# A change to a kernel

A Trainium2 kernel in raw Bass. Each change is traced through the code before it is run; then its result is given, and at the end why.

## The inputs

From the reference program:

~~~python
kernel_name = 'mk_cond_seq_d1_seqx_r2_4bd396'
~~~

The reference program's inputs, by name, type and shape:

~~~text
x: float32 [8, 1024, 512]
cond_1024: float32 [8, 512]
L0_cond_Wqkv: float32 [512, 1536]
L0_cond_Wproj: float32 [512, 512]
L0_cond_bproj: float32 [512]
L0_cond_W1: float32 [512, 2048]
L0_cond_b1: float32 [2048]
L0_cond_W2: float32 [2048, 512]
L0_cond_b2: float32 [512]
L0_cond_g1: float32 [512]
L0_cond_be1: float32 [512]
L0_cond_g2: float32 [512]
L0_cond_be2: float32 [512]
L0_cond_Wada: float32 [512, 3072]
L0_cond_bada: float32 [3072]
~~~

## The kernel

This version passes the check below. Parts that the changes do not touch are left out, as marked.

~~~python
from contextlib import ExitStack
import concourse.bass as bass
from concourse import mybir
ALU = mybir.AluOpType
ACT = mybir.ActivationFunctionType
AX_X = mybir.AxisListType.X
F32 = mybir.dt.float32
F32R = mybir.dt.float32r
BF16 = mybir.dt.bfloat16
P = 128
EPS = 1e-5
MASKED = -1e30
LOWEST = -3e38
GH = 4
HALF = 512
QUART = 256
NCH = 20
SLOTS = NCH // 2
BODY_STEPS = 2 * NCH
BODY_SLOTS = 2 * SLOTS
ERING = 8
SRING = 2
XB = 512
NXR = XB // P
AHEAD = 3
A_TURNS = 4
# ... lines 27 to 53 stand in the diff
LOAD_K0_AT, LOAD_Q0_AT = 2, 0
RA = 256
OUT_LAG = 3
ATT_AT, ATT_SPLIT_AT, BASE_AT = 0, 1, 4
INVERT_AT, INVERT_FIRST_AT = {5: (0,), 7: (1,), 14: (2,), 15: (3,)}, {6: (0,), 7: (1,), 14: (2,), 15: (3,)}
# ... lines 59 to 69 left out
PIECE_BODY = 13
# ... lines 71 to 73 left out
def score_chunks():
    out = []
    for quarter in reversed(range(4)):
        for kt in range(2 * quarter + 2):
            q0 = max(QUART * quarter, P * kt)
# ... lines 79 to 98 stand in the diff
OTHER_SLOTS = [i for i in range(SLOTS) if i not in DIAG_SLOTS]
SUM_GROUPS = {True: [(0, 1, 2), (3,), (4, 5)] + [(i,) for i in range(6, SLOTS)], False: [(i,) for i in range(SLOTS)]}
HALF_ADDED = [i for g in SUM_GROUPS[True] for i in g[1:]]
HALF_ADDS = len(HALF_ADDED)
def sum_place(h, i, with_a):
    groups = SUM_GROUPS[with_a]
    n = next(n for n, g in enumerate(groups) if i in g)
    last = groups[n - SRING][-1]
    return (h * len(groups) + n) % SRING, groups[n], last if n >= SRING else last - SLOTS
SUMS_END = {with_a: [g[-1] for g in groups] for with_a, groups in SUM_GROUPS.items()}
assert all({groups[-2][-1], groups[-1][-1]} <= set(DIAG_SLOTS) and groups[-1] == (9,) for groups in SUM_GROUPS.values())
LAST_SLOT = {CHUNKS[2 * i][0]: i for i in DIAG_SLOTS}
assert len(CHUNKS) == NCH and SLOTS % SRING == 0
assert sorted((qt, part) for chunks, _ in MAXES for qt, part, _, _ in chunks) == \
    [(qt, part) for qt in range(8) for part in range(1 + qt // 4)]
def item_at(s):
    for n, shares in enumerate(A_SHARES):
        if s < len(shares):
            return n, sum(shares[:s]), sum(shares[:s + 1])
        s -= len(shares)
    return None
def item_ended(s):
    at = item_at(s) if s >= 0 else None
    return at[0] if at and at[2] == A_MM and at[1] < A_MM else None
def mod_place(n, half):
    return (32 * (2 * n + half), 0, 0) if n < 2 else (32 * (n - 2), 1, 256 * half)
def wait(eng, sem, value):
    if isinstance(value, int) and value <= 0:
        return
    eng.wait_ge(sem, value)
def build(nc, x, cond, Wqkv, Wproj, bproj, W1, b1, W2, b2, g1, be1, g2, be2, Wada, bada, out):
    B, T, D = x.shape
    H, HD = 16, 32
    F = W1.shape[1]
    KT = D // P
# ... lines 134 to 138 left out
    NIT = B * IPB
    NU = NIT // 2
    NXB = ROWS // XB
    NA = ROWS // RA
    NR = RA // P
    KTN = T // P
# ... lines 145 to 148 left out
    v_dram = nc.dram_tensor("values", (ROWS, D), F32, kind="Internal").ap()
    o_dram = nc.dram_tensor("attended", (D, ROWS), F32, kind="Internal").ap()
    s_dram = nc.dram_tensor("sums", (H, ROWS), F32, kind="Internal").ap()
    mod_dram = nc.dram_tensor("modulation", (6, B, D), F32, kind="Internal").ap()
    with ExitStack() as keep:
        sems = {}
        def sem(name):
            if name not in sems:
                sems[name] = keep.enter_context(nc.semaphore(name))
            return sems[name]
        def sb(stack, name, shape, dt=F32):
            return stack.enter_context(nc.sbuf_tensor(name, shape, dt))
        def sb_full_low(stack, name, shape):
            with nc.sbuf_tensor(name + "_full", shape, F32) as full:
# ... lines 163 to 171 left out
        att = ExitStack()
# ... lines 173 to 177 left out
        qk_hl = sb(att, "qk_hl", [P, QK_RING, 2, XB])
        vout = sb(att, "vout", [P, V_RING, D])
        with nc.sbuf_tensor("wada", [P, 6, KT, D], F32) as wada:
# ... lines 181 to 191 left out
        qmx = sb(att, "qmx", [P, 2, T], F32R)
        kmx = sb(att, "kmx", [P, 2, T], F32R)
        kst = sb(att, "kst", [P, GH, T + QUART], F32R)
        o_sb = sb(att, "o_sb", [P, 2, HALF])
        mask_q = sb(att, "mask_q", [P, 1, 1, P])
        mask_b = sb(att, "mask_b", [P, 1, P], BF16)
        ident_b = sb(att, "ident_b", [P, P], BF16)
        sT = sb(att, "sT", [P, KT, B])
        stats = sb(att, "stats", [P, NXR, 6])
        aggr = sb(att, "aggr", [P, NXR, 2])
        rstd = sb(att, "rstd", [P, NXR])
        veps = sb(att, "veps", [P, NXR])
        ones = sb(att, "ones", [P, HD])
        mx = sb(att, "mx", [P, 2, GH, KTN])
        mxc = sb(att, "mxc", [P, 2, GH, KTN // 2])
        m_row = sb(att, "m_row", [GH * KTN, P], F32R)
        psS = psum(att, "psS", [P, GH, HALF])
        psT = psum(att, "psT", [P, 2, HALF])
        psA = psum(att, "psA", [P, 2, HALF])
        psO = psA[:, 0, :]
        att.close()
# ... lines 213 to 267 left out
        def mod_turned(n, k):
            at = mod_place(n, k // 2)[0]
# ... lines 270 to 278 left out
        def normalised(ia):
            return xn_first if isinstance(ia, int) and ia <= AHEAD else xin[:]
        def modulated(ia, k):
            return normalised(ia).rearrange("p r (k c) -> p k r c", k=KT)[:, k]
        def ended(u, s, with_a, after_a):
            if s >= 0:
# ... lines 285 to 294 stand in the diff
            return psT[:, 1, :] if not alone else psA[:, 0 if ia > 0 else k % 2, :]
        def key_cols(kt, par):
            c = P * kt + (T if kt < 2 and par else 0)
            return slice(c, c + P)
        block = keep.enter_context(nc.Block())
        @block.sync
        def _(sp):
# ... lines 302 to 304 left out
            def load_x(ia, r):
                if r == 0:
                    if isinstance(ia, int) and ia <= AHEAD + 1:
                        wait(sp, sem("xn_ready"), ia)
# ... lines 309 to 321 left out
            def store_gates():
                for n in (2, 5):
                    at, part, _ = mod_place(n, 0)
# ... lines 325 to 370 left out
                wait(sp, sem("max_formed"), u * (2 * NMX) + (ahead - 1) * NMX)
# ... lines 372 to 452 left out
                sp.wait_ge(sem("max_formed"), NIT * NMX)
# ... lines 454 to 474 left out
            def body(u, with_a, with_ln, after_a, pieces):
                last = isinstance(u, int) and u == NU - 1
                for s in range(BODY_STEPS):
# ... lines 478 to 486 left out
                    if r == LOAD_MAX_AT and not last:
                        load_max(u, h + 2)
                    if last and s == FIRST_LOAD_AT:
                        load_first()
                    if r == LOAD_V_AT and not ends:
                        load_v(u, h + 1)
                    if r in O_STORE_AT:
# ... lines 494 to 500 stand in the diff
                        load_x(u + AHEAD + 1, LOAD_X_AT.index(s))
                    if s in (1, 2, 3, 4) and s - 1 < pieces:
                        load_piece(u, s - 1)
                    if last and s == FIRST_GATES_AT:
                        load_first_gates()
                    if last and s == FIRST_RELOAD_AT:
                        load_attended(1)
                    if last and s == W2_EARLY_AT:
                        sp.wait_ge(sem("scores_ready"), (u * BODY_STEPS + NCH) * 2 + 4 * (LAST_SLOT[2] + 1))
# ... lines 510 to 519 left out
            sp.wait_ge(sem("pv_done"), NIT * SLOTS)
# ... lines 521 to 544 left out
        def _(pe):
# ... lines 546 to 574 left out
            def a_turn(ia, k, alone, exps=0):
                bank = turn_bank(ia, k, alone)
                if k == 0:
                    pe.wait_ge(sem("xn_ready"), ia + 1)
                if not alone:
                    pe.wait_ge(sem("exp_done"), exps)
                elif ia > 0 and k == 0:
                    pe.wait_ge(sem("a_copied"), (ia - 1) * A_ITEMS + TURN_AFTER_ALONE[0])
                elif ia > 0:
                    pe.wait_ge(sem("a_modulated"), ia * A_TURNS + k)
                elif k >= 2:
                    pe.wait_ge(sem("a_modulated"), k - 1)
                for r in range(NXR):
                    mm = pe.transpose(bank[:, r * P:(r + 1) * P], normalised(ia)[:, r, k * P:(k + 1) * P], ident[:])
                mm.then_inc(sem("a_turned"), 1)
            def a_item(ia, n, first, end, alone):
                bank = item_bank(n, alone)
                if first == 0:
# ... lines 593 to 596 left out
                    elif alone and n == 1:
                        pe.wait_ge(sem("a_copied"), ia * A_ITEMS)
                    elif alone and n <= TURN_AFTER_ALONE[0]:
                        pe.wait_ge(sem("a_copied"), ia * A_ITEMS + n - 1)
                    else:
                        pe.wait_ge(sem("a_copied"), ia * A_ITEMS + n)
                for q in range(first, end):
# ... lines 604 to 607 left out
                    if n < A_NQK:
                        m = n % 2 * IPB + n // 2
                        a, w = ((xm_h, wqkv_h), (xm_l, wqkv_h), (xm_h, wqkv_l))[q % 3]
                        mm = pe.matmul(psA[:, bank, :], w[:, k, m * P:(m + 1) * P], a[:, k, :], **ends)
                    else:
                        m = n - A_NQK
                        a, w = ((xm_h, wqkv_h), (xm_h, wqkv_l), (xm_l, wqkv_h))[q % 3]
                        mm = pe.matmul(psA[:, bank, :], a[:, k, m * P:(m + 1) * P], w[:, k, 2 * D:3 * D], **ends)
                    if n == A_ITEMS - 1 and q % 3 == 2 and k < KT - 1:
# ... lines 617 to 637 stand in the diff
                mm.then_inc(sem("max_formed"), 1)
            def max_turn(u, ahead):
                pe.wait_ge(sem("max_joined"), u * 2 + ahead + 1)
                pe.transpose(psS[0:GH * KTN, 0, 0:P], mxc[:].rearrange("p s h t -> p (s h t)"), ident[:])\
                  .then_inc(sem("max_turned"), 1)
            def scores(u, s, hp, with_a, with_ln):
                h, c = divmod(s, NCH)
                quarter, kt, q0, w = CHUNKS[c]
                if hp == 0 and kt == 0:
                    pe.wait_ge(q_loaded[quarter], (u * 2 + h + 1) * 32)
                    if quarter % 2 == 1:
                        pe.wait_ge(m_loaded[quarter // 2], (u * 2 + h + 1) * 16)
                if hp == 0 and kt % 2 == 0 and quarter == 3:
                    pe.wait_ge(k_loaded[kt // 2], (u * 2 + h + 1) * 32)
                first = 2 * s + hp
                wait(pe, sem("exp_done"), u * (2 * BODY_STEPS) + (first - 1 if with_a or first < 3 else first - 2))
                if with_ln and hp == 1 and s - 1 in TURN_AT:
                    pe.wait_ge(sem("a_modulated"), (u + AHEAD + 1) * A_TURNS + TURN_AT.index(s - 1) + 1)
                bank = score_bank(s, hp, with_a)
                for d in range(2):
                    hd = 2 * hp + d
                    mm = pe.matmul(bank[:, d, 0:w], kst[0:97, hd, key_cols(kt, h)], qst[0:97, q0 // HALF, hd, q0 % HALF:q0 % HALF + w],
                                   start=True, stop=True, skip_group_check=True)
                mm.then_inc(sem("scores_ready"), 1)
            def added_sums(u, t, with_a):
                h, i = divmod(t, SLOTS)
                place, slots, _ = sum_place(h, i, with_a)
                pe.wait_ge(sem("added"), (u * 2 + h) * SLOTS + i + 1)
                past(pe, "pe")
                for hd in range(GH):
                    mm = pe.matmul(psO[HD * hd:HD * (hd + 1), QUART:2 * QUART], ones[:],
                                   es[:, place, hd, :], start=False, stop=True,
                                   skip_group_check=True)
                mm.then_inc(sem("summed"), len(slots))
            def values(u, t):
                if t < 0:
                    u, t = u - 1, t + BODY_SLOTS
                h, i = divmod(t, SLOTS)
                it = u * 2 + h
                if i == 0:
                    pe.wait_ge(v_loaded[h], (u + 1) * 16)
                if CHUNKS[2 * i][1] == 0:
                    wait(pe, sem("o_copied"), it * 4 + 3 - CHUNKS[2 * i][0])
                if i in DIAG_SLOTS:
                    pe.wait_ge(sem("masked"), it * len(DIAG) + 2 * DIAG_SLOTS.index(i) + 2)
                else:
                    pe.wait_ge(sem("exp_done"), (u * BODY_STEPS + 2 * t + 2) * 2)
                past(pe, "pe")
                for d in range(2):
                    quarter, kt, q0, w = CHUNKS[2 * i + d]
                    c = q0 - QUART * quarter
                    for hd in range(GH):
                        mm = pe.matmul(psO[HD * hd:HD * (hd + 1), c:c + w], vst[:, h, kt, HD * hd:HD * (hd + 1)],
                                       e[:, (2 * t + d) % ERING, hd, 0:w], start=(kt == 0), stop=True,
                                       skip_group_check=True)
                if i not in DIAG_SLOTS:
                    mm.then_inc(sem("pv_done"), 1)
            def diagonal_sums(u, t):
                if t < 0:
                    u, t = u - 1, t + BODY_SLOTS
                with_a = u < NU - AHEAD
                h, i = divmod(t, SLOTS)
                it = u * 2 + h
                if i in DIAG_SLOTS:
                    place, slots, _ = sum_place(h, i, with_a)
                    first = 0 if len(slots) > 1 else P
                    if first:
                        for hd in range(GH):
                            pe.matmul(psO[HD * hd:HD * (hd + 1), QUART:QUART + P], ones[:],
                                      e[:, 2 * t % ERING, hd, 0:P], start=False, stop=True, skip_group_check=True)
                    pe.wait_ge(sem("added"), it * SLOTS + i + 1)
                    past(pe, "pe")
                    for hd in range(GH):
                        mm = pe.matmul(psO[HD * hd:HD * (hd + 1), QUART + first:2 * QUART], ones[:],
                                       es[:, place, hd, 0:QUART - first], start=False, stop=True, skip_group_check=True)
                        if hd == 0 and len(slots) > 1:
                            mm.then_inc(sem("summed"), len(slots) - 1)
                    mm.then_inc(sem("pv_done"), 1)
            def project(u, par, r):
# ... lines 717 to 720 left out
                wait(pe, sem("gated"), NR * (u - 1) + r + 1 if not isinstance(u, int) or u > 0 else 0)
                n = 0
                for k in range(KT):
                    for a, w in ((a_h, wp_h), (a_h, wp_l), (a_l, wp_h)):
                        mm = pe.matmul(psP[:, r, :], a[par][:, k, r * P:(r + 1) * P], w[:, k, :],
# ... lines 726 to 769 stand in the diff
                a_turn(0, k, True)
            for ia in range(AHEAD):
                for n in range(A_ITEMS):
                    if ia == 0 and n < 2:
                        pe.wait_ge(sem("wqkv_lo"), n + 1)
                    if ia == 0 and n == A_NQK:
                        pe.wait_ge(sem("wqkv_lo_pool"), KT)
                    a_item(ia, n, 0, A_MM, True)
                    if (ia, n) == (0, MOD_FORM_AT):
                        modulation(2, 6)
# ... lines 780 to 802 stand in the diff
                if isinstance(u, int) and u == 0 and m == 0:
                    pe.wait_ge(sem("exp_done"), NU * BODY_STEPS * 2)
                if isinstance(u, int) and u == 0 and m == 2:
                    pe.wait_ge(sem("o_copied"), 4 * NIT)
                wait(pe, sem("gelu_done"), u * FT + m - 3)
                n = 0
                for k in range(KT):
                    for w, a in ((w1_h, a_h), (w1_h, a_l), (w1_l, a_h)):
                        mm = pe.matmul(psH[:, m % 4, 0:RA], w[:, k, m * P:(m + 1) * P], a[par][:, k, :],
                                       start=(n == 0), stop=(n == 3 * KT - 1))
                        n += 1
                mm.then_inc(sem("hidden_ready"), 1)
            def mlp_rows(u, m, r):
                if m == 0:
                    wait(pe, sem("gated2"), 2 * u - 1 + r if not isinstance(u, int) or u > 0 else 0)
                for n, (a, w) in enumerate(((h_h, w2_h), (h_h, w2_l), (h_l, w2_h))):
                    mm = pe.matmul(psY[:, r, :], a[:, m % 4, r * P:(r + 1) * P], w[:, w2_at(m), :],
# ... lines 820 to 822 left out
            def mlp_out(u, m):
# ... lines 824 to 826 left out
                for r in range(NR):
                    mm = mlp_rows(u, m, r)
                mm.then_inc(sem("mlp_done"), 1)
            def rows(u, par, prepare):
# ... lines 831 to 851 left out
            for m, r in LAST_OUT:
                pe.wait_ge(sem("h_lo"), (NA - 1) * FT + m + 1)
                mm = mlp_rows(NA - 1, m, r)
# ... lines 855 to 857 left out
        def _(act):
            def load_bada(n, half):
                at, part, c = mod_place(n, half or 0)
# ... lines 861 to 880 left out
            def a_copy(ia, n, alone):
                if n < A_NQK:
                    wait(act, qk_stored[n % QK_RING], (ia * (A_NQK // QK_RING) + n // QK_RING) * 16)
                    dst, src = qk_hl[:, n % QK_RING, LOW[n % 2]], psA[:, item_bank(n, alone), :]
                else:
                    m = n - A_NQK
                    wait(act, v_stored[m % V_RING], (ia * (A_NV // V_RING) + m // V_RING) * 16)
# ... lines 888 to 893 stand in the diff
                if s % 2 == 0:
                    wait(act, sem("pv_done"), u * BODY_SLOTS + s // 2 - 2)
                    wait(act, sem("added"), u * BODY_SLOTS + s // 2 - 3)
                for hp in range(2):
                    act.wait_ge(sem("scores_ready"), (u * BODY_STEPS + s) * 2 + hp + 1)
                    act.activation(e[:, s % ERING, 2 * hp:2 * hp + 2, 0:w], score_bank(s, hp, with_a)[:, :, 0:w],
                                   ACT.Exp, scale=SCALE).then_inc(sem("exp_done"), 1)
            def o_copy(u, it, n):
                i = u * 2 + it
                wait(act, o_stored[n % 2], i * 64 + n // 2 * 32)
                act.wait_ge(sem("pv_done"), i * SLOTS + LAST_SLOT[3 - n] + 1)
                act.activation(o_sb[:, n % 2, :], psO, ACT.Copy).then_inc(sem("o_copied"), 1)
            def piece_high(u, q):
                n = (u - PIECE_BODY) * 4 + q
                act.wait_ge(sem(f"w1p_loaded{q}"), (u - PIECE_BODY + 1) * 16)
                act.activation(wa_h[:, bass.ds(n, 1)], wa[:, bass.ds(n, 1)], ACT.Copy)\
                   .then_inc(sem("w1p_hi"), 1)
            def v_store(ia, n):
                m = n - A_NQK
                act.wait_ge(sem("a_copied"), ia * A_ITEMS + n + 1)
                past(act, "act")
                act.dma_start(v_dram[bass.ds(ia * XB + m * P, P)], vout[:, m]).then_inc(v_stored[m], 16)
            def place_max(u, ahead, half):
                wait(act, sem("scores_ready"),
# ... lines 918 to 930 left out
            def w2_high(n):
                if n == 0:
                    act.wait_ge(sem("pv_done"), NIT * SLOTS - 2)
                    act.wait_ge(sem("added"), NIT * SLOTS - 2)
                if n == W2_EARLY:
                    act.wait_ge(sem("added"), NIT * SLOTS)
                act.wait_ge(sem(f"w2_loaded{n}"), 16)
                act.activation(w2_piece(w2_h, n), w2_piece(w2_full, n), ACT.Copy).then_inc(sem("w2_hi"), 1)
            def body(u, with_a, with_ln, after_a, pieces):
                last = isinstance(u, int) and u == NU - 1
                for s in range(BODY_STEPS):
                    h, r = divmod(s, NCH)
                    if r in O_COPY_AT:
                        back, n = O_COPY_AT[r]
                        if not (isinstance(u, int) and u == 0 and h < back):
                            o_copy(u, h - back, n)
                    exps(u, s, with_a)
                    item = ended(u, s - 1, with_a, after_a)
                    if item and item[1] >= A_NQK:
                        v_store(*item)
                    if r in PLACE_AT and not (last and h + PLACE_AT[r][0] == 2):
# ... lines 952 to 957 stand in the diff
                        piece_high(u, PIECE_AT[s])
                    if last and s == FIRST_MODULATE_AT:
                        act.wait_ge(sem("small_loaded"), 5 * 16)
                        modulate2(0, 0)
            def wqkv_high(c):
# ... lines 963 to 972 stand in the diff
                a_modulate(0, k, True)
            for c in (1, 2):
                wqkv_high(c)
            for ia in range(AHEAD):
# ... lines 977 to 983 stand in the diff
                        a_modulate(ia + 1, TURN_AFTER_ALONE.index(n), True)
                    if (ia, n) == PLACE_ALONE_AT:
                        place_max(0, 0, 1)
                v_store(ia, A_ITEMS - 1)
            act.wait_ge(sem("masks_ready"), 1)
            act.activation(mask_b[:], mask_q[:, 0], ACT.Copy).then_inc(sem("products_ready"), 1)
            act.wait_ge(sem("ident_ready"), 1)
            act.activation(ident_b[:], ident[:], ACT.Copy).then_inc(sem("products_ready"), 1)
# ... lines 992 to 1002 left out
            def gelu(u, m):
                wait(act, sem("mlp_done"), u * FT + m - 3)
# ... lines 1005 to 1007 left out
            def rows(u, par, prepare):
# ... lines 1009 to 1022 left out
        def _(dve):
            dve.memset(mx[:], LOWEST).then_inc(sem("mx_set"), 1)
# ... lines 1025 to 1078 left out
            def a_split(ia, k):
                dve.wait_ge(sem("a_modulated"), ia * A_TURNS + k + 1)
                if not (isinstance(ia, int) and ia == 0):
                    past(dve, "dve")
                    if k < KT - 1:
                        dve.wait_ge(sem("xm_freed"), (ia - 1) * (KT - 1) + k + 1)
                    else:
                        dve.wait_ge(sem("a_formed"), ia * A_ITEMS)
                high, low = (t[:, k].rearrange("p (r c) -> p r c", c=P) for t in (xm_h, xm_l))
# ... lines 1088 to 1112 stand in the diff
                dve.wait_ge(sem("max_reduced"), i * NMX + NMX)
                first, second = (mx[:, part].rearrange("p h (s t) -> p s h t", s=2) for part in range(2))
                dve.tensor_tensor(mxc[:], first, second, ALU.max).then_inc(sem("max_joined"), 1)
            def max_row(u, ahead):
                i = u * 2 + ahead
                for s in range(2):
                    wait(dve, m_loaded[s], i * 16)
                dve.wait_ge(sem("max_turned"), i + 1)
                dve.tensor_copy(m_row[:], psS[0:GH * KTN, 0, 0:P]).then_inc(sem("m_turned"), 1)
            def body(u, with_a, with_ln, after_a):
                last = isinstance(u, int) and u == NU - 1
                for s in range(BODY_STEPS):
                    h, r = divmod(s, NCH)
                    if r == JOIN_AT and not (last and h == 1):
# ... lines 1127 to 1143 stand in the diff
                        ln_aggregate(u + AHEAD + 1)
                    if with_ln and s in LN_NORM_AT:
                        normalise(u + AHEAD + 1, LN_NORM_AT.index(s))
# ... lines 1147 to 1150 left out
            for k in range(KT):
                a_split(0, k)
            wqkv_low(1)
            dve.wait_ge(sem("mx_set"), 1)
            dve.wait_ge(sem("masks_ready"), 1)
# ... lines 1156 to 1162 stand in the diff
                    if n == 3 and ia < AHEAD - 1:
                        layer_norm(ia + 1)
                    if (ia, n) == (0, MOD_FORM_AT + 1):
# ... lines 1166 to 1329 left out
        def _(pool):
# ... lines 1331 to 1350 left out
                    pool.wait_ge(sem("qk_hi"), ia * A_NQK + n + 1)
# ... lines 1352 to 1372 left out
            def add(u, t, with_a):
                h, i = divmod(t, SLOTS)
                place, slots, last = sum_place(h, i, with_a)
                first, second, to = e[:, 2 * t % ERING], e[:, (2 * t + 1) % ERING], es[:, place]
                if i in DIAG_SLOTS:
                    pool.wait_ge(sem("masked"), (u * 2 + h) * len(DIAG) + 2 * DIAG_SLOTS.index(i) + 2)
                    first, second, to = first[:, :, P:QUART], second[:, :, 0:P], to[:, :, 0:P]
                else:
                    pool.wait_ge(sem("exp_done"), (u * BODY_STEPS + 2 * t + 2) * 2)
                if i != slots[0]:
                    pool.wait_ge(sem("half_added"), (u * 2 + h) * HALF_ADDS + HALF_ADDED.index(i) + 1)
                    if i in DIAG_SLOTS:
                        to = es[:, place, :, P:QUART]
                    pool.tensor_tensor(to, to, second, ALU.add).then_inc(sem("added"), 1)
                    return
                if last % SLOTS in DIAG_SLOTS:
                    wait(pool, sem("pv_done"), u * BODY_SLOTS + h * SLOTS + last + 1)
                else:
                    wait(pool, sem("summed"), (u * 2 + h) * len(OTHER_SLOTS) + OTHER_SLOTS.index(last) + 1)
                past(pool, "pool")
                pool.tensor_tensor(to, first, second, ALU.add).then_inc(sem("added"), 1)
# ... lines 1394 to 1402 left out
            def body(u, with_a, with_ln, after_a, pieces):
                for s in range(BODY_STEPS):
                    mask(u, s)
                    if s % 2 == 0:
# ... lines 1407 to 1413 stand in the diff
                        a_rstd(u + AHEAD + 1)
                    if isinstance(u, int) and u == NU - 1 and s == FIRST_RSTD_AT:
                        rstd_2(0)
                    for part in range(2):
                        q = PIECE_AT.get(s - PIECE_LOW_LAG - 2 * part)
                        if q is not None and q < pieces:
                            piece_low(u, q, part)
# ... lines 1421 to 1445 left out
            def rows(u, prepare):
# ... lines 1447 to 1482 left out
~~~

## The check

Each version is built for the chip and then run in the instruction-level simulator with its race detector on. The run must end, and the outputs must be finite and agree with the reference within bounds. A version can fail by a data race, a semaphore race, a deadlock, NaN or inf, wrong values, a read of memory that it has not written, or a refusal by the build. The simulator fills memory that was never written with NaN and refuses most reads of bytes that still belong to an earlier tile.

## Change 1, to the kernel above

~~~diff
--- before.py
+++ after.py
@@ -27,27 +27,34 @@
 A_NQK, A_NV = 8, 4
 A_ITEMS = A_NQK + A_NV
 A_MM = 12
-A_SHARES = ((6, 0, 6), (2, 8, 2), (6, 0, 6), (1, 5, 1, 5), (2, 8, 2), (5, 1, 5, 1)) * 2
+A_SHARES = ((6, 6), (3, 3, 3, 3), (3, 3, 3, 3), (3, 3, 3, 3), (6, 6), (3, 3, 3, 3),
+            (6, 6), (3, 3, 3, 3), (5, 3, 2, 2), (5, 3, 2, 2), (6, 6), (5, 3, 2, 2))
 A_STORE_LAG = 2
-LATE_END, HIGH_LATE, LOW_LATE, STORE_LATE = 5, 2, 3, 4
 Q, K = 0, 1
 HIGH = (1, 0)
 LOW = (0, 1)
 QK_RING = 4
 V_RING = 4
-TURN_AT, TURN_PRODUCTS = (23, 29, 33, 35), (2, 3, 2, 3)
+TURN_AT, TURN_PRODUCTS = (25, 29, 33, 35), 3
 TURN_AFTER_ALONE = (7, 8, 9, 10)
-SPLIT_AT, SPLIT_LAST_AT = {37: 0, 38: 1, 39: 2}, 0
+SPLIT_AT, SPLIT_LAST_AT = {37: 0, 38: 1, 39: 2}, 39
 LOAD_X_AT = (2, 3, 4, 5)
 LN_STATS_AT, LN_AGGR_AT, LN_NORM_AT = (8, 10, 12, 14), 15, (17, 18, 19, 20)
-MAX_AT = {1: (1, 3), 3: (1, 4), 5: (1, 5), 7: (1, 6), 9: (1, 7), 11: (1, 8)} | {15: (2, 0), 17: (2, 1), 19: (2, 2)}
-MAX_ALONE_AT = {(1, 5): (0, 0), (1, 6): (0, 1), (1, 7): (0, 2), (1, 8): (0, 3), (1, 9): (0, 4), (2, 0): (0, 5),
-                (2, 1): (0, 6), (2, 3): (0, 7), (2, 4): (0, 8), (2, 7): (1, 0), (2, 8): (1, 1), (2, 9): (1, 2)}
+VISITS = {1: (-1,), 5: (0, 1), 9: (2, 3), 13: (4, 5), 15: (6,), 19: (7, 8)}
+SUMS_AT = {9: 2, 15: 5, 19: 7}
+MAX_AT = {True: {13: (2, (0, 1), (2,)), 15: (2, (3, 4), (5,)), 19: (2, (6, 7), (8,)),
+                 1: (1, (9, 10), (11,)), 5: (1, (12, 13), (14,)), 9: (1, (15, 16), (17,))},
+          False: {13: (2, (0, 1), ()), 15: (2, (2, 3), ()), 17: (2, (4, 5), ()), 19: (2, (6, 7), ()),
+                  1: (1, (8, 9), ()), 3: (1, (10, 11), ()), 5: (1, (12, 13), ()), 7: (1, (14, 15), ()),
+                  9: (1, (16, 17), ())}}
+MAX_ALONE_AT = {(1, 5): (0, (0, 1)), (1, 6): (0, (2, 3)), (1, 7): (0, (4, 5)), (1, 8): (0, (6, 7)), (1, 9): (0, (8, 9)),
+                (2, 0): (0, (10, 11)), (2, 1): (0, (12, 13)), (2, 3): (0, (14, 15)), (2, 4): (0, (16, 17)),
+                (2, 7): (1, (0, 1)), (2, 8): (1, (2, 3)), (2, 9): (1, (4, 5)), (2, 10): (1, (6, 7)), (2, 11): (1, (8,))}
 TURN_ALONE_AT, PLACE_ALONE_AT = (2, 6), (2, 8)
 MOD_FORM_AT, MOD_TURN_AT = 7, 9
-JOIN_AT, MAX_TURN_AT = 12, 14
+JOIN_AT, MAX_TURN_AT = 10, 12
 PLACE_AT = {15: (1, 1), 1: (0, 0)}
-LOAD_MAX_AT, LOAD_V_AT = 9, 12
+LOAD_MAX_AT, LOAD_V_AT = 7, 12
 O_COPY_AT = {10: (0, 0), 16: (0, 1), 0: (1, 2), 2: (1, 3)}
 O_STORE_AT = {11: (0, 0), 17: (0, 1), 1: (1, 2), 3: (1, 3)}
 LOAD_QK_AT = {8: 3, 14: 2, 18: 1}
@@ -79,20 +86,26 @@
             out.append((quarter, kt, q0, QUART * (quarter + 1) - q0))
     return out
 MAXES = (
+    (((3, 0, 0, 512),), slice(3, 4)),
     (((4, 0, 0, 512),), None),
+    (((0, 0, 0, 128), (2, 0, 0, 384)), slice(0, 4, 3)),
+    (((7, 1, 512, 512),), slice(3, 4)),
     (((5, 0, 0, 512),), None),
+    (((4, 1, 512, 128), (6, 1, 512, 384)), slice(0, 4, 3)),
     (((6, 0, 0, 512),), None),
-    (((0, 0, 0, 128), (2, 0, 0, 384)), slice(0, 4, 3)),
+    (((7, 0, 0, 512),), None),
     (((1, 0, 0, 256), (5, 1, 512, 256)), slice(1, 4, 2)),
-    (((7, 1, 512, 512),), slice(3, 4)),
-    (((3, 0, 0, 512),), slice(3, 4)),
-    (((4, 1, 512, 128), (6, 1, 512, 384)), slice(0, 4, 3)),
-    (((7, 0, 0, 512),), None),
 )
-NMX = len(MAXES)
-MASKED_PIECES = [n for n, (_, diag) in enumerate(MAXES) if diag is not None]
+PAIRS = GH // 2
+NMX = PAIRS * len(MAXES)
+MASKED_CHUNKS = [n for n in range(NMX) if MAXES[n // PAIRS][1] is not None]
 def placed(chunks):
     return [(*chunk, sum(c[3] for c in chunks[:n])) for n, chunk in enumerate(chunks)]
+def max_chunks(u, h, r, with_a):
+    d, first, behind = MAX_AT[with_a].get(r, (0, (), ()))
+    if isinstance(u, int) and not with_a and (u, h, r) == (PIECE_BODY, 0, 1):
+        first = first[1:]
+    return d, first, behind
 CHUNKS = score_chunks()
 DIAG = [c for c, (_, kt, q0, _) in enumerate(CHUNKS) if q0 == P * kt]
 DIAG_SLOTS = [i for i in range(SLOTS) if 2 * i in DIAG]
@@ -285,10 +298,6 @@
                 return (u + AHEAD, item_ended(s)) if with_a and item_ended(s) is not None else None
             return (u - 1 + AHEAD, item_ended(s + BODY_STEPS)) if after_a and item_ended(s + BODY_STEPS) is not None \
                 else None
-        def formed(u, s, lag, late, with_a, after_a):
-            if (s - late) % NCH == LATE_END:
-                return ended(u, s - late, with_a, after_a)
-            return ended(u, s - lag, with_a, after_a) if (s - lag) % NCH != LATE_END else None
         def item_bank(n, alone):
             return n % 2 if alone and n <= TURN_AFTER_ALONE[0] else 1
         def turn_bank(ia, k, alone):
@@ -494,7 +503,7 @@
                         back, n = O_STORE_AT[r]
                         if not (isinstance(u, int) and u == 0 and h < back):
                             o_store(u, h - back, n)
-                    item = formed(u, s, A_STORE_LAG, STORE_LATE, with_a, after_a)
+                    item = ended(u, s - A_STORE_LAG, with_a, after_a)
                     if item and item[1] < A_NQK:
                         a_store(*item)
                     if with_ln and s in LOAD_X_AT:
@@ -617,21 +626,22 @@
                         mm.then_inc(sem("xm_freed"), 1)
                 if end == A_MM and first < A_MM:
                     mm.then_inc(sem("a_formed"), 1)
-            def max_item(u, ahead, n, masks):
+            def max_chunk(u, ahead, n, masks):
                 i = u * 2 + ahead
                 if n == 0:
                     pe.wait_ge(max_loaded[ahead % 2], (u + ahead // 2 + 1) * 32)
                     wait(pe, sem("m_turned"), i)
-                wait(pe, sem("max_reduced"), i * NMX + n)
-                for qt, part, k0, w, col in placed(MAXES[n][0]):
-                    for h in range(GH):
+                wait(pe, sem("max_reduced"), i * NMX + n - 1)
+                chunks, diag = MAXES[n // PAIRS]
+                pair = range(2 * (n % PAIRS), 2 * (n % PAIRS) + 2)
+                for qt, _, k0, w, col in placed(chunks):
+                    for h in pair:
                         rows = slice(HD * h, HD * (h + 1))
                         mm = pe.matmul(psS[:, h, col:col + w], qmx[rows, ahead % 2, qt * P:(qt + 1) * P],
                                        kmx[rows, ahead % 2, k0:k0 + w], start=True, stop=True,
                                        skip_group_check=True)
-                chunks, diag = MAXES[n]
                 if masks and diag is not None:
-                    for h in range(GH):
+                    for h in pair:
                         at = psS[:, h].rearrange("p (j c) -> p j c", c=P)[:, diag]
                         mm = pe.matmul(at, ident_b[:], mask_b[:].to_broadcast([P, len(chunks) if diag.step else 1, P]),
                                        start=False, stop=True, skip_group_check=True)
@@ -726,44 +736,54 @@
                                        start=(n == 0), stop=(n == 3 * KT - 1))
                         n += 1
                 mm.then_inc(sem("projected"), 1)
-            def body(u, with_a, with_ln):
-                last = isinstance(u, int) and u == NU - 1
+            def body(u, with_ln):
                 for s in range(BODY_STEPS):
                     h, r = divmod(s, NCH)
-                    slot = s % 2 == 1 and not (u == 0 and s == 1)
-                    between = s % 2 == 1 and not with_a
-                    piece = MAX_AT.get(r)
-                    if piece and last and h + piece[0] >= 2:
-                        piece = None
-                    sums = slot and s // 2 >= 2 and (s // 2 - 2) % SLOTS in [i for i in SUMS_END[with_a] if i not in DIAG_SLOTS]
-                    at = item_at(s) if with_a else None
-                    late = s % 2 == 1 and at is not None and at[1] == 0
-                    if at and with_ln and s - 1 in TURN_AT:
-                        sooner = at[1] + TURN_PRODUCTS[TURN_AT.index(s - 1)]
-                        a_item(u + AHEAD, at[0], at[1], sooner, False)
-                        at = (at[0], sooner, at[2])
-                    scores(u, s, 0, with_a, with_ln)
-                    if between and piece:
-                        max_item(u, h + piece[0], piece[1], True)
-                    elif between and sums:
-                        added_sums(u, s // 2 - 2, with_a)
-                    scores(u, s, 1, with_a, with_ln)
-                    if at and not late:
-                        a_item(u + AHEAD, *at, False)
+                    n, first, end = item_at(s)
+                    if with_ln and s - 1 in TURN_AT:
+                        a_item(u + AHEAD, n, first, first + TURN_PRODUCTS, False)
+                        first += TURN_PRODUCTS
+                    scores(u, s, 0, True, with_ln)
+                    scores(u, s, 1, True, with_ln)
+                    a_item(u + AHEAD, n, first, end, False)
+                    if r == MAX_TURN_AT:
+                        max_turn(u, h + 1)
+                    if r not in VISITS:
+                        continue
+                    d, ahead, behind = max_chunks(u, h, r, True)
+                    for chunk in ahead:
+                        max_chunk(u, h + d, chunk, False)
+                    for i in VISITS[r] if u > 0 or s > 1 else ():
+                        values(u, h * SLOTS + i)
+                        if r in SUMS_AT and i == VISITS[r][0]:
+                            added_sums(u, h * SLOTS + SUMS_AT[r], True)
+                        diagonal_sums(u, h * SLOTS + i)
+                    for chunk in behind:
+                        max_chunk(u, h + d, chunk, False)
+                    if with_ln and s in TURN_AT:
+                        a_turn(u + AHEAD + 1, TURN_AT.index(s), False, (u * BODY_STEPS + s + 1) * 2)
+            def body_alone(u):
+                last = u == NU - 1
+                for s in range(BODY_STEPS):
+                    h, r = divmod(s, NCH)
+                    d, chunks, _ = max_chunks(u, h, r, False)
+                    if last and h + d >= 2:
+                        chunks = ()
+                    sums = s % 2 == 1 and s // 2 >= 2 and (s // 2 - 2) % SLOTS in \
+                        [i for i in SUMS_END[False] if i not in DIAG_SLOTS]
+                    scores(u, s, 0, False, False)
+                    for chunk in chunks:
+                        max_chunk(u, h + d, chunk, True)
+                    if sums and not chunks:
+                        added_sums(u, s // 2 - 2, False)
+                    scores(u, s, 1, False, False)
                     if r == MAX_TURN_AT and not (last and h == 1):
                         max_turn(u, h + 1)
-                    if piece and not between:
-                        max_item(u, h + piece[0], piece[1], not with_a)
-                    if slot:
-                        t = s // 2
-                        if sums and (piece or not between):
-                            added_sums(u, t - 2, with_a)
-                        values(u, t - 1)
-                        diagonal_sums(u, t - 1)
-                    if with_ln and s in TURN_AT:
-                        a_turn(u + AHEAD + 1, TURN_AT.index(s), False, (u * BODY_STEPS + s + 1) * 2)
-                    if late:
-                        a_item(u + AHEAD, *at, False)
+                    if s % 2 == 1:
+                        if sums and chunks:
+                            added_sums(u, s // 2 - 2, False)
+                        values(u, s // 2 - 1)
+                        diagonal_sums(u, s // 2 - 1)
                     if last and s in FIRST_PROJECT_AT:
                         project(0, 0, FIRST_PROJECT_AT.index(s))
             for k in range(A_TURNS):
@@ -780,23 +800,23 @@
                     if (ia, n) == (0, MOD_TURN_AT):
                         mod_turn(3, 4, 8)
                     if (ia, n) in MAX_ALONE_AT:
-                        ahead, piece = MAX_ALONE_AT[ia, n]
-                        if (ahead, piece) == (0, 0):
+                        ahead, chunks = MAX_ALONE_AT[ia, n]
+                        if ahead == chunks[0] == 0:
                             pe.wait_ge(sem("coef_ready"), 2 * KT)
-                        max_item(0, ahead, piece, False)
+                        for chunk in chunks:
+                            max_chunk(0, ahead, chunk, False)
                     if (ia, n) == TURN_ALONE_AT:
                         max_turn(0, 0)
                     if n in TURN_AFTER_ALONE:
                         a_turn(ia + 1, TURN_AFTER_ALONE.index(n), True)
             pe.wait_ge(sem("kst_set"), 1)
             pe.wait_ge(sem("ones_set"), 1)
-            body(0, True, True)
-            for u in range(1, NU - AHEAD - 1):
-                body(u, True, True)
-            body(NU - AHEAD - 1, True, False)
+            for u in range(NU - AHEAD - 1):
+                body(u, True)
+            body(NU - AHEAD - 1, False)
             pe.wait_ge(sem("products_ready"), 2)
             for u in range(NU - AHEAD, NU):
-                body(u, False, False)
+                body_alone(u)
             def hidden(u, par, m):
                 if m == 0:
                     pe.wait_ge(sem("rows_lo"), u + 1)
@@ -888,6 +908,10 @@
                     dst, src = vout[:, m % V_RING], psA[:, item_bank(n, alone), :]
                 act.wait_ge(sem("a_formed"), ia * A_ITEMS + n + 1)
                 act.activation(dst, src, ACT.Copy).then_inc(sem("a_copied"), 1)
+            def a_high(ia, n):
+                act.wait_ge(sem("a_copied"), ia * A_ITEMS + n + 1)
+                act.activation(qk_hl[:, n % QK_RING, HIGH[n % 2]].bitcast(F32R), qk_hl[:, n % QK_RING, LOW[n % 2]],
+                               ACT.Copy).then_inc(sem("qk_hi"), 1)
             def exps(u, s, with_a):
                 c = s % NCH
                 w = CHUNKS[c][3]
@@ -952,6 +976,8 @@
                         place_max(u, h + PLACE_AT[r][0], PLACE_AT[r][1])
                     if with_a and item_ended(s) is not None:
                         a_copy(u + AHEAD, item_ended(s), False)
+                        if item_ended(s) < A_NQK:
+                            a_high(u + AHEAD, item_ended(s))
                     if with_ln and s in TURN_AT:
                         a_modulate(u + AHEAD + 1, TURN_AT.index(s), False)
                     if s in PIECE_AT and PIECE_AT[s] < pieces:
@@ -963,10 +989,6 @@
                 act.wait_ge(sem(f"wqkv_loaded{c}"), 16)
                 cols = slice(c * D, (c + 1) * D)
                 act.activation(wqkv_h[:, :, cols], wqkv[:, :, cols], ACT.Copy).then_inc(sem("wqkv_hi"), 1)
-            def a_high_alone(ia, n):
-                act.wait_ge(sem("a_copied"), ia * A_ITEMS + n + 1)
-                act.activation(qk_hl[:, n % QK_RING, HIGH[n % 2]].bitcast(F32R), qk_hl[:, n % QK_RING, LOW[n % 2]],
-                               ACT.Copy).then_inc(sem("qk_hi"), 1)
             wqkv_high(0)
             act.wait_ge(sem("coef_ready"), KT)
             for k in range(A_TURNS):
@@ -977,7 +999,7 @@
                 for n in range(A_ITEMS):
                     a_copy(ia, n, True)
                     if n < A_NQK:
-                        a_high_alone(ia, n)
+                        a_high(ia, n)
                     if n > A_NQK:
                         v_store(ia, n - 1)
                     if n in TURN_AFTER_ALONE:
@@ -1088,25 +1110,20 @@
                 dve.tensor_copy(high, modulated(ia, k)).then_inc(sem("xm_hi"), 1)
                 dve.wait_ge(sem("xm_hi"), ia * KT + k + 1)
                 dve.tensor_tensor(low, modulated(ia, k), high.bitcast(F32), ALU.subtract).then_inc(sem("xm_lo"), 1)
-            def a_high(ia, n):
-                if n < A_NQK:
-                    dve.wait_ge(sem("a_copied"), ia * A_ITEMS + n + 1)
-                    full = qk_hl[:, n % QK_RING, LOW[n % 2]]
-                    dve.tensor_tensor(qk_hl[:, n % QK_RING, HIGH[n % 2]].bitcast(F32R), full, full, ALU.max)\
-                       .then_inc(sem("qk_hi"), 1)
-            def max_item(u, ahead, n, masks):
+            def max_chunk(u, ahead, n, masks):
                 i = u * 2 + ahead
-                chunks, diag = MAXES[n]
+                chunks, diag = MAXES[n // PAIRS]
+                pair = slice(2 * (n % PAIRS), 2 * (n % PAIRS) + 2)
                 if n == 0:
                     wait(dve, sem("max_joined"), i)
                 dve.wait_ge(sem("max_formed"), i * NMX + n + 1)
                 if masks and diag is not None:
-                    at = psS[:].rearrange("p h (j c) -> p h j c", c=P)[:, :, diag]
-                    dve.tensor_tensor(at, at, mask_q[:].to_broadcast([P, GH, len(chunks), P]), ALU.add)\
+                    at = psS[:, pair].rearrange("p h (j c) -> p h j c", c=P)[:, :, diag]
+                    dve.tensor_tensor(at, at, mask_q[:].to_broadcast([P, 2, len(chunks) if diag.step else 1, P]), ALU.add)\
                        .then_inc(sem("max_masked"), 1)
-                    dve.wait_ge(sem("max_masked"), i * len(MASKED_PIECES) + MASKED_PIECES.index(n) + 1)
+                    dve.wait_ge(sem("max_masked"), i * len(MASKED_CHUNKS) + MASKED_CHUNKS.index(n) + 1)
                 for qt, part, _, w, col in placed(chunks):
-                    reduce = dve.tensor_reduce(mx[:, part, :, qt], psS[:, :, col:col + w], AX_X, ALU.max)
+                    reduce = dve.tensor_reduce(mx[:, part, pair, qt], psS[:, pair, col:col + w], AX_X, ALU.max)
                 reduce.then_inc(sem("max_reduced"), 1)
             def max_join(u, ahead):
                 i = u * 2 + ahead
@@ -1127,17 +1144,17 @@
                         max_join(u, h + 1)
                     if r == MAX_TURN_AT and not (last and h == 1):
                         max_row(u, h + 1)
-                    if with_a and s == SPLIT_LAST_AT and not (isinstance(u, int) and u == 0):
-                        a_split(u + AHEAD, KT - 1)
                     if with_ln and s in SPLIT_AT:
                         a_split(u + AHEAD + 1, SPLIT_AT[s])
-                    if r in MAX_AT:
-                        d, n = MAX_AT[r]
-                        if not (last and h + d >= 2):
-                            max_item(u, h + d, n, with_a)
-                    item = formed(u, s, 1, HIGH_LATE, with_a, after_a)
-                    if item:
-                        a_high(*item)
+                    d, first, behind = max_chunks(u, h, r, with_a)
+                    if last and h + d >= 2:
+                        first = behind = ()
+                    for n in first:
+                        max_chunk(u, h + d, n, with_a)
+                    if with_ln and s == SPLIT_LAST_AT:
+                        a_split(u + AHEAD + 1, KT - 1)
+                    for n in behind:
+                        max_chunk(u, h + d, n, with_a)
                     if with_ln and s in LN_STATS_AT:
                         ln_stats(u + AHEAD + 1, LN_STATS_AT.index(s))
                     if with_ln and s == LN_AGGR_AT:
@@ -1156,7 +1173,8 @@
             for ia in range(AHEAD):
                 for n in range(A_ITEMS):
                     if (ia, n) in MAX_ALONE_AT:
-                        max_item(0, *MAX_ALONE_AT[ia, n], True)
+                        for chunk in MAX_ALONE_AT[ia, n][1]:
+                            max_chunk(0, MAX_ALONE_AT[ia, n][0], chunk, True)
                     if (ia, n) == TURN_ALONE_AT:
                         max_join(0, 0)
                         max_row(0, 0)
@@ -1407,7 +1425,7 @@
                         half_add(u, s // 2, with_a)
                     else:
                         add(u, s // 2, with_a)
-                    item = formed(u, s, 1, LOW_LATE, with_a, after_a)
+                    item = ended(u, s - 1, with_a, after_a)
                     if item:
                         a_low(*item)
                     if with_ln and s == LN_AGGR_AT:
~~~

### Trace

**1. Hunks in diff order.**
- Constants: new `A_SHARES`, `TURN_AT` (23→25), `TURN_PRODUCTS` 3, `SPLIT_LAST_AT` 39, `VISITS`, `SUMS_AT`, `MAX_AT` by phase, `MAX_ALONE_AT` with chunk tuples, `JOIN_AT` 10, `MAX_TURN_AT` 12, `LOAD_MAX_AT` 7.
- `MAXES` is reordered; `NMX = PAIRS * len(MAXES)`; `max_chunks` is added.
- `formed` is replaced by `ended` in sync and pool.
- PE: `max_chunk` fills two banks of `psS`; `body` visits values in groups; `body_alone` is new.
- ACT: `a_high` moves here from DVE, incrementing `qk_hi`.
- DVE: `max_chunk` reduces a pair; the last split moves to s=39.

**2. Are the pieces complete?** `MAXES` has nine entries: 3; 4; 0+2; 7.1; 5; 4.1+6.1; 6; 7.0; 1+5.1. That is 12 (qt, part) pairs, as the assert wants (4 + 4·2). NMX is 18. The diagonals: tile 3 and 7.1 at column block 3; 0+2 and 4.1+6.1 at blocks 0 and 3; 1+5.1 at blocks 1 and 3. The slices travel with their entries, so they match.

**3. Does each item get chunks 0..17 once, in order?** The prologue gives item 0 chunks 0..17 by (2,4), and item 1 chunks 0..8 by (2,11). Body 0, h=0, r=1,5,9 gives 9..17 of item 1. At r=13,15,19 item h+2 gets 0..8, and the next half continues with d=1 at 9. The alone phase splits at 8: its r=1 is (8,9). At the seam body 12 has done 0..8, and `first = first[1:]` at (13,0,1) leaves (9,). PE passes integers there. DVE's call of body 13 is left out. In the last body both engines drop h+d ≥ 2. The total is NIT·18, which the `max_formed` wait uses.

**4. `psS` reuse.** `wait(pe, sem("max_reduced"), i * NMX + n - 1)`: for n=5, chunks 0..3 are reduced, and chunk 3 was the last in banks 2,3. For n=1 the wait is i·18, so old chunk 17 is out. For n=0 it is i·18−1, covering chunk 16, and bank 0 also holds the turned maxima. `wait(pe, sem("m_turned"), i)` covers that: `max_turn` for item 2u+h+1 at r=12 yields m_turned 2u+h+2 = i at r=13. PE writes one pair while DVE reads the other, and these are different 2 KiB banks, which the Trainium skill's page on PSUM says do not collide.

**5. The join.** Chunk 17 is at r=9, `max_join` at r=10, turn and `max_row` at r=12, half-1 place at r=15. `max_row` waits `m_loaded` ≥ i·16; the preceding item's half 0 is placed at r=1. No circle forms there. `load_max` at r=7 waits (2u+h+1)·18, items before the one in progress, which finished a half earlier.

**6. Masks.** DVE masks in the prologue and with_a, PE in the alone phase. `max_masked` counts i·len(MASKED_CHUNKS)+index+1, and every chunk up to item 27's 8 is DVE-masked in order; no later wait uses it. The DVE operand is [P,2,1 or 2,128] on fp32 PSUM with an SBUF mask, so just one PSUM input.

**7. Can grouped values starve the `e` ring?** Slot completions are: 0,1 at r=5; 2,3 at 9; 4,5 at 13; 6 at 15; 7,8 at 19; 9 at next r=1. ACT at even s waits `pv_done` for s//2−2 slots: s=6 needs slot 0 (s=5); s=10 slot 2 (9); s=12 slot 3 (9); s=14 slot 4 (13); s=16 slot 5 (13); s=18 slot 6 (15); s=20 slot 7 (19); s=22 slot 8 (19); s=24 slot 9 (21). Each is issued by PE before it needs those exps. The tightest pairs are one step apart, and they hold. `values(1)` at r=5 needs 4 steps of exps only.

**8. `es` and the sums.** Diagonal slots are 3,6,8,9. With-a groups end at 2,3,5,6,7,8,9. Pool `add(4)` (s=9) waits summed 3: `added_sums(2)` at r=9 needs added 3, from `add(2)` at s=5. `add(6)` (s=13) waits `pv_done` of slot 3 (r=9). `add(7)` (s=15) waits summed 5: at r=15 PE runs `values(6)` first, needing masks which `add(6)` already required, then `added_sums(5)`. `add(8)` needs slot 6. `add(9)` (s=19) needs summed 6, issued after `values(7)`. No cycle. Steps of `summed` are 3,2,1 = 6 per half, equal to len(OTHER_SLOTS).

**9. `psO` quarters.** `values(4)` waits o_copied it·4+1, copied at ACT r=10 after slot 3 (r=9). `values(7)` needs the copy at r=16, after slot 6 at 15. `values(9)` at r=1 needs the copy at r=0 after slot 8. `values(0)` at r=5 needs the copy at r=2 after slot 9. Each quarter's non-diagonal sums precede its final `diagonal_sums`, and follow the kt=0 start. Body 0, s=1 is skipped; s=21 runs slot 9.

**10. Item shares.** Steps: 0,1 | 2–5 | 6–9 | 10–13 | 14,15 | 16–19 | 20,21 | 22–25 | 26–29 | 30–33 | 34,35 | 36–39. They total 40, with every item summing to 12. After turns at 25,29,33,35, steps 26,30,34,36 start with shares 5,5,6,5, all ≥ 3, so first+3 stays inside. Does `continue` lose a turn? r = 5,9,13,15 are all in `VISITS`, so none is lost. Item n+1 waits a copy that ACT makes after exps of the step before; those scores are already issued. The hp=1 scores wait for a_modulated before reusing the turn bank, and ACT's copy precedes the modulate without needing PE's next step.

**11. The last split.** At s=39, `a_split(u+AHEAD+1, 3)` waits a_formed (u+4)·12, met by item 11, formed in PE's s=39 before its visit. DVE does chunks 6,7 first, then the split, then 8; PE's chunk 8 needs only chunk 6 reduced. k=0,1,2 at 37,38,39 need xm_freed from q=2,5,8, run in s=36,37,38. Body 11 splits ia=15, so body 12 is served. ia=3 remains with the left-out prologue, since the old code skipped u=0. `xin` is read earlier than before, ahead of the load at s=2.

**12. `a_high` on ACT.** It waits `a_copied`, so the same-engine read after write is guarded by a semaphore. The ring slot was cleared by the `qk_stored` wait in `a_copy`. Pool's low part waits `qk_hi` ia·8+n+1, one step after; the store is two after. Item n+4 comes at least ten steps later. The form is that of the old `a_high_alone`. The count stays 8 per ia, one incrementing engine, since DVE's version is gone.

**13. Prologue additions.** PE chunks 6,7 at (2,10) wait for 4 and 5 reduced, which DVE does at (2,9). If a DVE split then blocks on item (2,11), PE still reaches that item. Chunk 8 follows it.

**14. Weighing.** No printed line gives a fault. The riskiest access is PE's write of a `psS` pair during DVE's reduction, closed by `i * NMX + n - 1` together with `m_turned`; next is the `pv_done` slack of step 7. What remains is hidden code: `place_max`, `past`, `score_bank`, DVE's body calls. The forecast is a pass.

Verdict before the run: it passes the check (chance of passing: 82 in 100).

### Result

The version passed the check. It also gave the right result on a Trainium2 chip.

## Why change 1 passed

A near version failed with a data race:

~~~text
PsumBankConflict: PSUM bank conflict (core 0): DVE READ(psS) and the earlier PE WRITE(psS) both use PSUM bank 0, partitions 0-31, and nothing orders them: the earlier instruction is PE instruction #305 and engine DVE is only synchronized with PE instructions through #304.
Prior Instruction I-2128 :  PE Matmult out=[dt.float32@psS_set+256:[[2048, 128], [1, 256]]] in=[dt.float32r@kmx_set+256:[[2048, 32], [1, 256]], dt.float32r@qmx_set+512:[[2048, 32], [1, 128]]] start_tensor_calc=True stop_tensor_calc=True tile_size=(32, 128) tile_position=(0, 0) 
[cut]
~~~

From that version to this one (the hunks that bear on the fault; 2 others are left out):

~~~diff
--- before.py
+++ after.py
@@ -87,14 +87,17 @@
     return out
 MAXES = (
-    (((4, 0, 0, 256),), None), (((4, 1, 256, 256),), None), (((0, 1, 0, 128), (2, 1, 256, 128)), slice(0, 2)),
-    (((5, 0, 0, 256),), None), (((5, 1, 256, 256),), None), (((5, 2, 512, 256),), slice(1, 2)),
-    (((6, 0, 0, 256),), None), (((6, 1, 256, 256),), None), (((7, 3, 768, 256),), slice(1, 2)),
-    (((6, 2, 512, 256),), None), (((2, 0, 0, 256),), None), (((4, 3, 512, 128), (6, 3, 768, 128)), slice(0, 2)),
-    (((7, 0, 0, 256),), None), (((7, 1, 256, 256),), None), (((3, 1, 256, 256),), slice(1, 2)),
-    (((7, 2, 512, 256),), None), (((3, 0, 0, 256),), None), (((1, 0, 0, 256),), slice(1, 2)),
+    (((3, 0, 0, 512),), slice(3, 4)),
+    (((4, 0, 0, 512),), None),
+    (((0, 0, 0, 128), (2, 0, 0, 384)), slice(0, 4, 3)),
+    (((7, 1, 512, 512),), slice(3, 4)),
+    (((5, 0, 0, 512),), None),
+    (((4, 1, 512, 128), (6, 1, 512, 384)), slice(0, 4, 3)),
+    (((6, 0, 0, 512),), None),
+    (((7, 0, 0, 512),), None),
+    (((1, 0, 0, 256), (5, 1, 512, 256)), slice(1, 4, 2)),
 )
-NMX = len(MAXES)
-MAX_PARTS = 4
-MASKED_PIECES = [n for n, (_, diag) in enumerate(MAXES) if diag is not None]
+PAIRS = GH // 2
+NMX = PAIRS * len(MAXES)
+MASKED_CHUNKS = [n for n in range(NMX) if MAXES[n // PAIRS][1] is not None]
 def placed(chunks):
     return [(*chunk, sum(c[3] for c in chunks[:n])) for n, chunk in enumerate(chunks)]
@@ -630,16 +633,16 @@
                     wait(pe, sem("m_turned"), i)
                 wait(pe, sem("max_reduced"), i * NMX + n - 1)
-                chunks, diag = MAXES[n]
-                base = QUART * (n % 2)
+                chunks, diag = MAXES[n // PAIRS]
+                pair = range(2 * (n % PAIRS), 2 * (n % PAIRS) + 2)
                 for qt, _, k0, w, col in placed(chunks):
-                    for h in range(GH):
+                    for h in pair:
                         rows = slice(HD * h, HD * (h + 1))
-                        mm = pe.matmul(psS[:, h, base + col:base + col + w], qmx[rows, ahead % 2, qt * P:(qt + 1) * P],
+                        mm = pe.matmul(psS[:, h, col:col + w], qmx[rows, ahead % 2, qt * P:(qt + 1) * P],
                                        kmx[rows, ahead % 2, k0:k0 + w], start=True, stop=True,
                                        skip_group_check=True)
                 if masks and diag is not None:
-                    for h in range(GH):
-                        at = psS[:, h, base:base + QUART].rearrange("p (j c) -> p j c", c=P)[:, diag]
-                        mm = pe.matmul(at, ident_b[:], mask_b[:].to_broadcast([P, len(range(2)[diag]), P]),
+                    for h in pair:
+                        at = psS[:, h].rearrange("p (j c) -> p j c", c=P)[:, diag]
+                        mm = pe.matmul(at, ident_b[:], mask_b[:].to_broadcast([P, len(chunks) if diag.step else 1, P]),
                                        start=False, stop=True, skip_group_check=True)
                 mm.then_inc(sem("max_formed"), 1)
@@ -1110,28 +1113,22 @@
             def max_chunk(u, ahead, n, masks):
                 i = u * 2 + ahead
-                chunks, diag = MAXES[n]
-                base = QUART * (n % 2)
+                chunks, diag = MAXES[n // PAIRS]
+                pair = slice(2 * (n % PAIRS), 2 * (n % PAIRS) + 2)
                 if n == 0:
                     wait(dve, sem("max_joined"), i)
                 dve.wait_ge(sem("max_formed"), i * NMX + n + 1)
-                tiles = psS[:, :, base:base + QUART].rearrange("p h (j c) -> p h j c", c=P)
                 if masks and diag is not None:
-                    at = tiles[:, :, diag]
-                    dve.tensor_tensor(at, at, mask_q[:].to_broadcast([P, GH, len(range(2)[diag]), P]), ALU.add)\
+                    at = psS[:, pair].rearrange("p h (j c) -> p h j c", c=P)[:, :, diag]
+                    dve.tensor_tensor(at, at, mask_q[:].to_broadcast([P, 2, len(chunks) if diag.step else 1, P]), ALU.add)\
                        .then_inc(sem("max_masked"), 1)
-                    dve.wait_ge(sem("max_masked"), i * len(MASKED_PIECES) + MASKED_PIECES.index(n) + 1)
-                (qt, part, *_), pair = chunks[0], len(chunks) > 1
-                if pair:
-                    reduce = dve.tensor_reduce(mx[:, part, :, qt:qt + 3:2], tiles, AX_X, ALU.max)
-                else:
-                    reduce = dve.tensor_reduce(mx[:, part, :, qt], psS[:, :, base:base + QUART], AX_X, ALU.max)
+                    dve.wait_ge(sem("max_masked"), i * len(MASKED_CHUNKS) + MASKED_CHUNKS.index(n) + 1)
+                for qt, part, _, w, col in placed(chunks):
+                    reduce = dve.tensor_reduce(mx[:, part, pair, qt], psS[:, pair, col:col + w], AX_X, ALU.max)
                 reduce.then_inc(sem("max_reduced"), 1)
             def max_join(u, ahead):
                 i = u * 2 + ahead
                 dve.wait_ge(sem("max_reduced"), i * NMX + NMX)
-                for half in range(2):
-                    parts = mx[:, :, :, half * (KTN // 2):(half + 1) * (KTN // 2)].rearrange("p a h t -> p h t a")
-                    join = dve.tensor_reduce(mxc[:, half], parts, AX_X, ALU.max)
-                join.then_inc(sem("max_joined"), 1)
+                first, second = (mx[:, part].rearrange("p h (s t) -> p s h t", s=2) for part in range(2))
+                dve.tensor_tensor(mxc[:], first, second, ALU.max).then_inc(sem("max_joined"), 1)
             def max_row(u, ahead):
                 i = u * 2 + ahead
~~~

The easiest place to break is `psS`, where PE forms one maximum chunk while DVE still reduces the one before. `wait(pe, sem("max_reduced"), i * NMX + n - 1)` leaves the preceding chunk unreduced in both versions. It is safe only if neighbouring chunks use different banks.

`psS` is [P, 4, 512] fp32, so each head fills one 2 KiB bank. Here `pair = range(2 * (n % PAIRS), 2 * (n % PAIRS) + 2)` puts even chunks in banks 0 and 1 and odd chunks in 2 and 3. DVE reduces the same `pair`. The count i·NMX + n − 1 covers chunk n−2, the previous user of those banks.

The near version separated neighbours only by columns, `base = QUART * (n % 2)`, across all four heads. Its message shows a PE write at `psS_set+256`, width 256, from `qmx_set+512` and `kmx_set+256`. That matches entry `(4, 1, 256, 256)`, chunk 1, head 0. The DVE read in bank 0 is likely chunk 0's reduction at columns 0 to 255; the message does not print it.

The rule is in the message ("both use PSUM bank 0, partitions 0-31, and nothing orders them") and in the Trainium skill's PSUM page: disjoint columns of one bank and quadrant still collide. The passing version also ran correctly on a chip; the near version's chip behaviour is not run.

The trace in hindsight. The forecast was right. Step 4 decided it: it took the lagging wait, recounted which chunk it covers (n=5: chunks 0 to 3), and closed the overlap by separate banks, with `m_turned` covering the turned maxima in bank 0. Step 3 left DVE's call for body 13 to unseen lines. Step 11 inferred the left-out prologue split for ia=3, and step 14 listed `place_max`, `past` and `score_bank` as unseen. The pass in the simulator and the right result on the chip show no failure from those in the runs made.

To carry over. When a PSUM double buffer lets PE run one chunk ahead of a DVE read, check that neighbouring chunks differ in bank (or quadrant), not just in columns, and that the lagging wait covers the last user of the same banks.
